# Shared-expert weight units copied into a contiguous DRAM scratch during attention and read from there by the FFN weight stream

A Trainium2 kernel in raw Bass, reviewed for correctness before it was run.

## The reference

~~~python
import numpy as np
import jax
import jax.numpy as jnp
def _softmax(x, axis=-1):
    return jax.nn.softmax(x, axis=axis)
def _gelu(x):
    return jax.nn.gelu(x, approximate=True)
def _silu(x):
    return jax.nn.silu(x)
def _sigmoid(x):
    return jax.nn.sigmoid(x)
def _layernorm(x, axis=-1, eps=1e-05):
    m = jnp.mean(x, axis=axis, keepdims=True)
    v = jnp.var(x, axis=axis, keepdims=True)
    return (x - m) / jnp.sqrt(v + eps)
def _scatter_add(tgt, idx, src, axis=0):
    return tgt.at[idx].add(src)
def _segment_sum(src, seg, n):
    return jax.ops.segment_sum(src, seg, n)
kernel_name = 'mk_flamingo_gated_d1_seqx_r4_1a95cb'
def setup_inputs(seed: int=0):
    np.random.seed(seed)
    _w = jnp.asarray
    def _rec_inputs():
        import jax
        import jax.numpy as jnp
        _rk = jax.random.key(seed)
        x = -0.0003929 + 0.9999 * jax.random.normal(jax.random.fold_in(_rk, 1), (8, 100, 512), jnp.float32)
        _lenS = 100 - jax.random.randint(jax.random.fold_in(_rk, 7), (8,), 0, max(1, 100 // 4) + 1, jnp.int32)
        _lenS2 = 361 - jax.random.randint(jax.random.fold_in(_rk, 8), (8,), 0, max(1, 361 // 4) + 1, jnp.int32)
        _ctx_1024P = jax.random.normal(jax.random.fold_in(_rk, 11), (8, 16, 256), jnp.float32)
        _ctx_1024c = jax.random.dirichlet(jax.random.fold_in(_rk, 511), 0.3 * jnp.ones((16,), jnp.float32), (8, 361))
        _ctx_1024t = jnp.einsum('bsk,bkd->bsd', _ctx_1024c, _ctx_1024P)
        _ctx_1024t = _ctx_1024t * jax.lax.rsqrt(jnp.mean(jnp.square(_ctx_1024t)) + 1e-12) * 0.953939
        ctx_1024 = -0.000494167 + 1.00018 * (_ctx_1024t + 0.3 * jax.random.normal(jax.random.fold_in(_rk, 611), (8, 361, 256), jnp.float32))
        _validS = jnp.arange(100)[None, :] < _lenS[:, None]
        _validS2 = jnp.arange(361)[None, :] < _lenS2[:, None]
        _causal = jnp.tril(jnp.ones((100, 100), dtype=bool))
        mask_BxS2_bf1 = jnp.ones((8, 361), dtype=bool)
        _g = jax.random.normal(jax.random.fold_in(_rk, 9001), (2, 1), jnp.float32)
        _g = jnp.sign(_g) * jnp.maximum(jnp.abs(_g), 1.0) + (_g == 0) * 1.0
        g_xattn = _g[0]
        g_ffn = _g[1]
        return (x, ctx_1024, mask_BxS2_bf1, g_xattn, g_ffn)
    x, ctx_1024, mask_BxS2_bf1, g_xattn, g_ffn = _rec_inputs()
    def _L0_xattn_setup():
        import jax, jax.numpy as jnp
        import numpy as np
        N_HEADS = 16
        N_KV_HEADS = 8
        HEAD_DIM = 128
        D_TEXT = 512
        D_VISION = 256
        GROUPS = N_HEADS // N_KV_HEADS
        key = jax.random.key(seed)
        ks = jax.random.split(key, 6)
        B, T_text, T_vis = (4, 512, 144)
        text_hidden = jax.random.normal(ks[0], (B, T_text, D_TEXT), dtype=jnp.float32)
        vision_tokens = jax.random.normal(ks[1], (B, T_vis, D_VISION), dtype=jnp.float32)
        vision_mask = jnp.ones((B, T_vis), dtype=bool)
        s = 0.02
        Wq = jax.random.normal(ks[2], (D_TEXT, N_HEADS * HEAD_DIM), dtype=jnp.float32) * s
        Wk = jax.random.normal(ks[3], (D_VISION, N_KV_HEADS * HEAD_DIM), dtype=jnp.float32) * s
        Wv = jax.random.normal(ks[4], (D_VISION, N_KV_HEADS * HEAD_DIM), dtype=jnp.float32) * s
        Wo = jax.random.normal(ks[5], (N_HEADS * HEAD_DIM, D_TEXT), dtype=jnp.float32) * s
        return {'text_hidden': text_hidden, 'vision_tokens': vision_tokens, 'vision_mask': vision_mask, 'Wq': Wq, 'Wk': Wk, 'Wv': Wv, 'Wo': Wo}
    _L0_xattn_all = _L0_xattn_setup()
    _L0_xattn_in = {k: v for k, v in _L0_xattn_all.items() if k in ('Wq', 'Wk', 'Wv', 'Wo')}
    del _L0_xattn_all
    def _L0_ffn_setup():
        import jax, jax.numpy as jnp
        import numpy as np
        HID = 512
        N_HEADS = 16
        N_KV = 16
        HEAD_DIM = HID // N_HEADS
        N_EXP = 8
        TOP_K = 2
        MOE_I = 352
        SH_I = 1408
        EPS = 1e-06
        ROPE_THETA = 1000000.0
        def _rms(x, w):
            v = jnp.mean(jnp.square(x), axis=-1, keepdims=True)
            return x * jax.lax.rsqrt(v + EPS) * w
        def _rope(q, k):
            S, D = (q.shape[1], q.shape[-1])
            inv = 1.0 / ROPE_THETA ** (jnp.arange(0, D, 2, dtype=jnp.float32) / D)
            freqs = jnp.arange(S, dtype=jnp.float32)[:, None] * inv[None, :]
            emb = jnp.concatenate([freqs, freqs], axis=-1)
            cos = jnp.cos(emb)[None, :, None, :]
            sin = jnp.sin(emb)[None, :, None, :]
            def rot(t):
                t1, t2 = (t[..., :D // 2], t[..., D // 2:])
                return jnp.concatenate([-t2, t1], axis=-1)
            return (q * cos + rot(q) * sin, k * cos + rot(k) * sin)
        key = jax.random.key(seed)
        ks = jax.random.split(key, 20)
        s = 0.02
        d = {'x': jax.random.normal(ks[0], (2, 256, HID), jnp.float32), 'w_ln1': jnp.ones((HID,), jnp.float32), 'wq': jax.random.normal(ks[1], (HID, N_HEADS * HEAD_DIM), jnp.float32) * s, 'bq': jnp.zeros((N_HEADS * HEAD_DIM,), jnp.float32), 'wk': jax.random.normal(ks[2], (HID, N_KV * HEAD_DIM), jnp.float32) * s, 'bk': jnp.zeros((N_KV * HEAD_DIM,), jnp.float32), 'wv': jax.random.normal(ks[3], (HID, N_KV * HEAD_DIM), jnp.float32) * s, 'bv': jnp.zeros((N_KV * HEAD_DIM,), jnp.float32), 'wo': jax.random.normal(ks[4], (N_HEADS * HEAD_DIM, HID), jnp.float32) * s, 'w_ln2': jnp.ones((HID,), jnp.float32), 'w_router': jax.random.normal(ks[5], (HID, N_EXP), jnp.float32) * s, 'w_gate_e': jax.random.normal(ks[6], (N_EXP, HID, MOE_I), jnp.float32) * s, 'w_up_e': jax.random.normal(ks[7], (N_EXP, HID, MOE_I), jnp.float32) * s, 'w_down_e': jax.random.normal(ks[8], (N_EXP, MOE_I, HID), jnp.float32) * s, 'w_sh_gate': jax.random.normal(ks[9], (HID, SH_I), jnp.float32) * s, 'w_sh_up': jax.random.normal(ks[10], (HID, SH_I), jnp.float32) * s, 'w_sh_down': jax.random.normal(ks[11], (SH_I, HID), jnp.float32) * s, 'w_sh_eg': jax.random.normal(ks[12], (HID, 1), jnp.float32) * s}
        return d
    _L0_ffn_all = _L0_ffn_setup()
    _L0_ffn_in = {k: v for k, v in _L0_ffn_all.items() if k in ('w_ln1', 'wq', 'bq', 'wk', 'bk', 'wv', 'bv', 'wo', 'w_ln2', 'w_router', 'w_gate_e', 'w_up_e', 'w_down_e', 'w_sh_gate', 'w_sh_up', 'w_sh_down', 'w_sh_eg')}
    del _L0_ffn_all
    return {'x': x, 'ctx_1024': ctx_1024, 'mask_BxS2_bf1': mask_BxS2_bf1, 'g_xattn': g_xattn, 'g_ffn': g_ffn, 'L0_xattn_Wq': _L0_xattn_in['Wq'], 'L0_xattn_Wk': _L0_xattn_in['Wk'], 'L0_xattn_Wv': _L0_xattn_in['Wv'], 'L0_xattn_Wo': _L0_xattn_in['Wo'], 'L0_ffn_w_ln1': _L0_ffn_in['w_ln1'], 'L0_ffn_wq': _L0_ffn_in['wq'], 'L0_ffn_bq': _L0_ffn_in['bq'], 'L0_ffn_wk': _L0_ffn_in['wk'], 'L0_ffn_bk': _L0_ffn_in['bk'], 'L0_ffn_wv': _L0_ffn_in['wv'], 'L0_ffn_bv': _L0_ffn_in['bv'], 'L0_ffn_wo': _L0_ffn_in['wo'], 'L0_ffn_w_ln2': _L0_ffn_in['w_ln2'], 'L0_ffn_w_router': _L0_ffn_in['w_router'], 'L0_ffn_w_gate_e': _L0_ffn_in['w_gate_e'], 'L0_ffn_w_up_e': _L0_ffn_in['w_up_e'], 'L0_ffn_w_down_e': _L0_ffn_in['w_down_e'], 'L0_ffn_w_sh_gate': _L0_ffn_in['w_sh_gate'], 'L0_ffn_w_sh_up': _L0_ffn_in['w_sh_up'], 'L0_ffn_w_sh_down': _L0_ffn_in['w_sh_down'], 'L0_ffn_w_sh_eg': _L0_ffn_in['w_sh_eg']}
def reference(x, ctx_1024, mask_BxS2_bf1, g_xattn, g_ffn, L0_xattn_Wq, L0_xattn_Wk, L0_xattn_Wv, L0_xattn_Wo, L0_ffn_w_ln1, L0_ffn_wq, L0_ffn_bq, L0_ffn_wk, L0_ffn_bk, L0_ffn_wv, L0_ffn_bv, L0_ffn_wo, L0_ffn_w_ln2, L0_ffn_w_router, L0_ffn_w_gate_e, L0_ffn_w_up_e, L0_ffn_w_down_e, L0_ffn_w_sh_gate, L0_ffn_w_sh_up, L0_ffn_w_sh_down, L0_ffn_w_sh_eg):
    import jax
    import jax.numpy as jnp
    def _L0_xattn_ref(text_hidden, vision_tokens, vision_mask, Wq, Wk, Wv, Wo):
        import jax, jax.numpy as jnp
        import numpy as np
        N_HEADS = 16
        N_KV_HEADS = 8
        HEAD_DIM = 128
        D_TEXT = 512
        D_VISION = 256
        GROUPS = N_HEADS // N_KV_HEADS
        B, T_text, _ = text_hidden.shape
        T_vis = vision_tokens.shape[1]
        scale = jnp.float32(np.sqrt(HEAD_DIM))
        q = (text_hidden @ Wq).reshape(B, T_text, N_HEADS, HEAD_DIM).transpose(0, 2, 1, 3)
        k = (vision_tokens @ Wk).reshape(B, T_vis, N_KV_HEADS, HEAD_DIM).transpose(0, 2, 1, 3)
        v = (vision_tokens @ Wv).reshape(B, T_vis, N_KV_HEADS, HEAD_DIM).transpose(0, 2, 1, 3)
        k = jnp.repeat(k, GROUPS, axis=1)
        v = jnp.repeat(v, GROUPS, axis=1)
        scores = jnp.einsum('bhtd,bhsd->bhts', q, k) / scale
        mask = vision_mask[:, None, None, :]
        scores = jnp.where(mask, scores, -jnp.inf)
        attn = jax.nn.softmax(scores, axis=-1)
        attn = jnp.nan_to_num(attn, nan=0.0)
        out = jnp.einsum('bhts,bhsd->bhtd', attn, v)
        out = out.transpose(0, 2, 1, 3).reshape(B, T_text, N_HEADS * HEAD_DIM)
        return out @ Wo
    def _L0_ffn_ref(x, w_ln1, wq, bq, wk, bk, wv, bv, wo, w_ln2, w_router, w_gate_e, w_up_e, w_down_e, w_sh_gate, w_sh_up, w_sh_down, w_sh_eg):
        import jax, jax.numpy as jnp
        import numpy as np
        HID = 512
        N_HEADS = 16
        N_KV = 16
        HEAD_DIM = HID // N_HEADS
        N_EXP = 8
        TOP_K = 2
        MOE_I = 352
        SH_I = 1408
        EPS = 1e-06
        ROPE_THETA = 1000000.0
        def _rms(x, w):
            v = jnp.mean(jnp.square(x), axis=-1, keepdims=True)
            return x * jax.lax.rsqrt(v + EPS) * w
        def _rope(q, k):
            S, D = (q.shape[1], q.shape[-1])
            inv = 1.0 / ROPE_THETA ** (jnp.arange(0, D, 2, dtype=jnp.float32) / D)
            freqs = jnp.arange(S, dtype=jnp.float32)[:, None] * inv[None, :]
            emb = jnp.concatenate([freqs, freqs], axis=-1)
            cos = jnp.cos(emb)[None, :, None, :]
            sin = jnp.sin(emb)[None, :, None, :]
            def rot(t):
                t1, t2 = (t[..., :D // 2], t[..., D // 2:])
                return jnp.concatenate([-t2, t1], axis=-1)
            return (q * cos + rot(q) * sin, k * cos + rot(k) * sin)
        B, S, H = x.shape
        h = _rms(x, w_ln1)
        q = (h @ wq + bq).reshape(B, S, N_HEADS, HEAD_DIM)
        k = (h @ wk + bk).reshape(B, S, N_KV, HEAD_DIM)
        v = (h @ wv + bv).reshape(B, S, N_KV, HEAD_DIM)
        q, k = _rope(q, k)
        rep = N_HEADS // N_KV
        if rep > 1:
            k = jnp.repeat(k, rep, axis=2)
            v = jnp.repeat(v, rep, axis=2)
        scores = jnp.einsum('bqhd,bkhd->bhqk', q, k) * HEAD_DIM ** (-0.5)
        causal = jnp.tril(jnp.ones((S, S), bool))
        scores = jnp.where(causal[None, None], scores, jnp.finfo(scores.dtype).min)
        attn = jax.nn.softmax(scores, axis=-1)
        ctx = jnp.einsum('bhqk,bkhd->bqhd', attn, v).reshape(B, S, N_HEADS * HEAD_DIM)
        x = x + ctx @ wo
        h = _rms(x, w_ln2).reshape(B * S, H)
        logits = h @ w_router
        probs = jax.nn.softmax(logits, axis=-1)
        top_w, top_i = jax.lax.top_k(probs, TOP_K)
        combine = jnp.sum(jax.nn.one_hot(top_i, N_EXP, dtype=h.dtype) * top_w[..., None], axis=1)
        g = jnp.einsum('th,ehi->eti', h, w_gate_e)
        u = jnp.einsum('th,ehi->eti', h, w_up_e)
        y = jnp.einsum('eti,eih->eth', jax.nn.silu(g) * u, w_down_e)
        routed = jnp.einsum('eth,te->th', y, combine)
        sh = jax.nn.silu(h @ w_sh_gate) * (h @ w_sh_up) @ w_sh_down
        sh = sh * jax.nn.sigmoid(h @ w_sh_eg)
        x = x + (routed + sh).reshape(B, S, H)
        return x
    x = x + jnp.tanh(g_xattn[0]) * _L0_xattn_ref(_layernorm(x, axis=-1), ctx_1024, mask_BxS2_bf1, L0_xattn_Wq, L0_xattn_Wk, L0_xattn_Wv, L0_xattn_Wo)
    x = x + jnp.tanh(g_ffn[0]) * _L0_ffn_ref(_layernorm(x, axis=-1), L0_ffn_w_ln1, L0_ffn_wq, L0_ffn_bq, L0_ffn_wk, L0_ffn_bk, L0_ffn_wv, L0_ffn_bv, L0_ffn_wo, L0_ffn_w_ln2, L0_ffn_w_router, L0_ffn_w_gate_e, L0_ffn_w_up_e, L0_ffn_w_down_e, L0_ffn_w_sh_gate, L0_ffn_w_sh_up, L0_ffn_w_sh_down, L0_ffn_w_sh_eg)
    return x
_drawn_inputs = setup_inputs
def setup_inputs(seed=0):
    import zlib
    import numpy as np
    out = dict(_drawn_inputs(seed))
    spreads = {'L0_ffn_w_ln1': (1.0, 0.2),
     'L0_ffn_bq': (0.0, 0.479),
     'L0_ffn_bk': (0.0, 0.8),
     'L0_ffn_bv': (0.0, 0.1),
     'L0_ffn_w_ln2': (1.0, 0.2)}
    factors = {'L0_xattn_Wq': 6.956, 'L0_xattn_Wk': 6.616}
    for name, (base, spread) in spreads.items():
        noise = np.random.default_rng([zlib.crc32(name.encode()), seed]).standard_normal(out[name].shape)
        drawn = base * np.exp(spread * noise) if base else spread * noise
        out[name] = jnp.asarray(drawn.astype(out[name].dtype))
    for name, factor in factors.items():
        out[name] = (out[name] * factor).astype(out[name].dtype)
    return out
~~~

## The kernel before

This version passed the check below.

Parts that the change does not touch are left out, as marked.

~~~python
from contextlib import ExitStack
from itertools import chain
import numpy as np
import concourse.bass as bass
from concourse import mybir
F = mybir.dt.float32
R = mybir.dt.float32r
BF = mybir.dt.bfloat16
U8 = mybir.dt.uint8
U32 = mybir.dt.uint32
I32 = mybir.dt.int32
ALU = mybir.AluOpType
ACT = mybir.ActivationFunctionType
AX = mybir.AxisListType.X
B, T, D = 8, 100, 512
S, C = 361, 256
SP = 362
NH, NKV, HD = 16, 8, 128
FH, FD = 16, 32
NE, EI = 8, 352
HB = 4
HT = HB * T
TT = B * T
KD = D // 128
CH = [(0, 128), (128, 128), (256, S - 256)]
NJ = 11
NB = 20
NP = 7
EC = [(0, 128), (128, 128), (256, EI - 256)]
XROWS = 2600
XW = D + NE + 1
TROWS = TT + 128
NS = HB * NKV
BIG = 2.0 ** 100
SB_START = 16512
SB_END = 229344
XS = float(1.0 / np.sqrt(np.float32(HD)))
FS = float(FD) ** -0.5
CONST = {"zero": 1, "eps": 3, "pad": 7, "causal": 10, "router": 11, "numbers": 19, "orders": 25, "split": 27}
ROUTE = {"order": 2, ("sg", 0): 5, "picks": 6, ("sg", 1): 8, "pad": 10, "eid": 11, "pos": 12, "idx": 13, "mine": 14}
SWAP = [(i + 16) % 32 for i in range(32)]
WO_AT = (NS - 6, NS, NS + 1, NS + 2)
AHEAD = {"x": 3, "f": 4, "e": 4}
SLOTS = {"x": 4, "f": 6, "e": 6}
class Region:
    def __init__(self, nc, start, end=SB_END):
        self.nc, self.at, self.end = nc, start, end
    def place(self, name, shape, dt=F):
        n = int(np.prod(shape[1:])) * {F: 4, R: 4, BF: 2, U8: 1, U32: 4, I32: 4}[dt]
        t = self.nc.alloc_sbuf_tensor_at(name, shape, dt, offset=self.at)
        self.at += (n + 31) // 32 * 32
        assert self.at <= self.end, (name, self.at, self.end)
        return t
    def ring(self, name, n, shape, dt=F):
        return [self.place(f"{name}{i}", shape, dt) for i in range(n)]
class Waiter:
    def __init__(self, eng):
        self.eng, self.met = eng, {}
    def wait_ge(self, semaphore, value):
        if self.met.get(id(semaphore), 0) < value:
            self.met[id(semaphore)] = value
            self.eng.wait_ge(semaphore, value)
def f32(ap):
    return ap.bitcast(F)
ROOT_TABLE = "natural_log_exp_and_others"
def steps_head():
    yield ("x_stat", 0, 0)
    yield ("x_stat", 0, 1)
    yield ("x_norm", 0, 0)
    yield ("x_stat", 0, 2)
    yield ("x_norm", 0, 1)
    yield ("x_stat", 0, 3)
    yield ("x_turn", 0, 0)
    yield ("fetch_x",)
    yield ("x_norm", 0, 2)
    yield ("x_turn", 0, 1)
    yield ("fetch_x",)
    yield ("x_norm", 0, 3)
    yield ("x_turn", 0, 2)
    yield ("fetch_x",)
    yield ("x_turn", 0, 3)
    yield ("ctx", 0)
    for n in range(2):
        yield ("fetch_x",)
        yield ("q", 0, n)
    yield ("constants",)
    for c in range(8):
        yield ("kv", c)
        yield ("fetch_x",)
        yield ("q", 0, 2 + c)
        if c in (3, 6):
            yield ("ct", c // 4)
            yield ("ctx", c // 4 + 1)
    yield ("causal",)
    for b in range(B):
        yield ("any", b)
        if b % 2:
            yield ("fetch_x",)
            yield ("q", 0, 10 + b // 2)
    for n in (14, 15):
        yield ("fetch_x",)
        yield ("q", 0, n)
    yield ("tanh",)
def wo_groups(half):
    return [[("fetch_x",), ("wo", half, u, f)] for u in range(1, 4) for f in range(KD)]
def norm_groups(half):
    out = []
    for i in range(HB + 2):
        out.append(([("x_stat", half, i)] if i < HB else []) + ([("x_norm", half, i - 1)] if 1 <= i <= HB else [])
                   + ([("x_turn", half, i - 2)] if i >= 2 else []))
    return out
# ... lines 112 to 144 left out
def up_groups(j, h, late=False):
    first, second = [("fetch",), ("gate", j, h)], [("fetch",), ("up", j, h)]
    if j == 0:
        return [first, second]
    hidden = [("hidden", j - 1, h)]
    return [first, second[:1] + hidden + second[1:]] if late else [first + hidden, second]
def down_groups(h):
    out = [[("fetch",), ("down", h, f, c)] for f in range(KD) for c in range(3)]
    out[0].insert(0, ("hidden", NJ - 1, h))
    return out
def steps_routed(s1):
# ... lines 156 to 175 left out
def steps_ffn():
# ... lines 177 to 238 left out
    yield ("moe1",)
    s0 = [g for j in range(1, NJ) for g in up_groups(j, 0, j == 1)]
    ep = epilogue_groups(1)
    for _ in range(9):
# ... lines 243 to 255 left out
    yield from take(s0)
    s1 = [g for j in range(NJ) for g in up_groups(j, 1)] + down_groups(1)
    yield from take(s1, 4)
    yield ("xload", 0)
# ... lines 260 to 263 left out
    yield ("sums",)
    yield from take(s1, len(s1) - 3)
    for b in range(B):
        yield ("final", b)
# ... lines 268 to 270 left out
def attention_jobs(half):
    b0, last = half * HB, half * HB + HB - 1
    steps = [(b, g) for b in range(b0, b0 + HB) for g in range(NKV)]
    out = [("k", b0, g) for g in range(3)]
    for i, (b, g) in enumerate(steps):
        if i + 3 < NS:
            out.append(("k", *steps[i + 3]))
        if b == b0 and g < 3:
            out.append(("v", b, 0, g))
        if 3 <= g <= 5:
            out.append(("v", b, 1, g - 3))
        if g == 1 and b > b0:
            out.append(("v", b, 0, 2))
        if b < last and g >= 6:
            out.append(("v", b + 1, 0, g - 6))
        if g == 5 and b + 2 <= last:
            out += [("ct", b + 2, k) for k in range(2)]
    return out
class Plan:
    def __init__(self):
# ... lines 291 to 294 left out
        for jobs in self.jobs:
            for at, key in enumerate(jobs):
                self.job[key], self.job_bank[key] = n + 1, 2 + at % 3
                n += 1
            self.job_end.append(n)
        self.ffn = list(steps_ffn())
        self.weights()
        self.banks()
        self.gates()
    def weights(self):
# ... lines 305 to 314 left out
        for s in self.ffn:
            if s[0] == "qk":
                f.append(signal("pe_qk"))
            elif s[0] == "vrow":
                f.append(signal("pe_fv", HB))
            elif s[:2] == ("vbat", 0):
                f += [("pe_fv", 2 * 8 + HB)] * KD
            elif s[0] == "po":
                f.append(signal("pe_po"))
            elif s[0] in ("gate", "up", "down"):
                self.value[s] = signal({"gate": "pe_gate", "up": "pe_up", "down": "pe_d"}[s[0]])
                f.append(self.value[s])
            elif s[0] in ("eg", "eu"):
                e += [(s[0], s[1], n) for n in range(2)]
# ... lines 329 to 335 left out
        for step in chain(steps_head(), more, steps_mid(), more, self.ffn):
            if step[0] == "kv":
                raws.append(step)
            elif step[0] in ("fetch", "fetch_x"):
                stream = "f" if step[0] == "fetch" else "x"
                if at[stream] < len(self.unit_done[stream]):
                    raws.append((stream, at[stream]))
                    at[stream] += 1
        self.raw, self.hi, self.lo, self.raw_lo = {}, {}, {}, []
        n_f = len(f)
        on_dve = range(n_f - 46, n_f)
        pool = dve = 0
        for n, key in enumerate(raws):
            self.raw[key] = n
            if key[0] == "kv":
                self.raw_lo.append(("dve_kv", key[1] + 1))
                continue
            self.hi[key] = len(self.hi) + 1
            if key[0] == "f" and key[1] in on_dve:
                dve += 1
                self.lo[key] = ("dve_w", dve)
            else:
                pool += 1
                self.lo[key] = ("pool_w", pool)
            self.raw_lo.append(self.lo[key])
        self.part_hi, self.part_lo = [], []
        count = {}
        for what, _, n in self.parts:
            self.part_hi.append(signal("act_e"))
            self.part_lo.append(signal("pool_e" if n == 0 and what != "ed" else "dve_e"))
    def banks(self):
        empty = {6: ("dve_x1", 7), 7: ("dve_x1", 8)}
# ... lines 368 to 372 left out
        def use(key, gone):
            nonlocal n
            bank = ring[n % len(ring)]
            self.bank[key], self.bank_free[key] = bank, empty[bank]
            empty[bank] = gone
            n += 1
        for s in self.ffn:
# ... lines 380 to 393 left out
            elif s[0] == "moe1":
                empty |= {0: ("act_fe", 32), 1: ("act_fe", 32), 2: ("act_fe", 32), 5: ("act_fe", 32), 3: ("act_ft", 16), 4: ("dve_cx", 8)}
                n, ring = 0, list(range(8))
            elif s[0] == "gate":
                gone = signal("act_th")
                use(s, gone if s[2] else signal("dve_silu"))
            elif s[0] == "up":
                use(s, signal("dve_gu"))
            elif s[0] == "down" and s[3] == 0:
# ... lines 403 to 417 left out
    def gates(self):
        self.tile = {}
        for s in self.ffn:
            if s[0] == "gate":
                self.tile[s[1:]] = len(self.tile)
def flamingo_kernel(nc, x, ctx_in, mask, g_x, g_f, Wq, Wk, Wv, Wo, w_ln1, wq, b_q, wk, b_k, wv, b_v, wo,
                    w_ln2, w_router, w_gate, w_up, w_down, sh_gate, sh_up, sh_down, sh_eg,
                    c_id, c_causal, c_cos, c_sin, s_x1, s_comb, out):
    top = ExitStack()
    plan = Plan()
    handles = {}
    def sem(name):
        if name not in handles:
            handles[name] = top.enter_context(nc.semaphore(name))
        return handles[name]
    banks = [top.enter_context(nc.psum_tensor(f"bank{i}", [128, 512], F)) for i in range(8)]
    P_ = Region(nc, SB_START)
# ... lines 435 to 457 left out
    Z = P_.place("Z", [T, B, D])
# ... lines 459 to 471 left out
    A_ = Region(nc, work0)
# ... lines 473 to 477 left out
    for i in range(2):
        PTh.append(A_.place(f"PTh{i}", [128, 3, 2 * T], R))
        PTl.append(A_.place(f"PTl{i}", [128, 3, 2 * T], R))
    SC = A_.ring("SC", 3, [T, 2, S])
    mx = A_.ring("mx", 3, [T, 4, 2])
    C_ = Region(nc, work0)
    YT = C_.place("YT", [128, KD, HT])
    XR = C_.place("XR", [T, HB, D])
    X = C_.place("X", [T, HB, D])
    XTh = C_.place("XTh", [128, KD, HT], R)
    XTl = C_.place("XTl", [128, KD, HT], R)
    F_ = Region(nc, ffn0, work0)
# ... lines 490 to 493 left out
    PQ = []
    for h in range(2):
# ... lines 496 to 500 left out
        if h == 0:
            PQ = F_.ring("PQ", 2, [128, 3, HT])
# ... lines 503 to 507 left out
    WR = F_.place("WR", [128, KD, 10])
    WRh = F_.place("WRh", [128, KD, 10], R)
    WRl = F_.place("WRl", [128, KD, 10], R)
    L = F_.place("L", [T, HB, 10])
# ... lines 512 to 517 left out
    LT = F_.place("LT", [10, HT])
# ... lines 519 to 530 left out
    mine = F_.place("mine", [T, B, NE])
    posf = F_.place("posf", [T, 2, B])
    idx = F_.place("idx", [T, 2, B], U32)
    weight = F_.place("weight", [128, NB])
    target = F_.place("target", [128, NB], U32)
    spot = F_.place("spot", [128, 1])
    io20 = F_.place("io20", [128, NB, NE])
    past = F_.place("past", [128, NB, NE])
    eidf = F_.place("eidf", [128, NB])
    eid = F_.place("eid", [128, NB], I32)
    E_ = Region(nc, work0 + 4 * (KD * HT + HB * D))
    ln1b = E_.place("ln1b", [T, D])
    HR = E_.ring("HR", 3, [T, XW])
    ring["f"] = E_.ring("wf", 6, [128, 2, 4, 128], R)
    y1 = E_.at
    PF = E_.ring("PF", 4, [T, 4, T])
    PTf = E_.ring("PTf", 6, [T, 4, T])
    YTf = Region(nc, work0).place("YTf", [128, KD, HT])
    H2 = Region(nc, ffn0, mid0)
    H2h, H2l = [None, None], [None, None]
    spare0 = H2.at
    H2h[0] = H2.place("H2h0", [128, KD, HT], R)
    H2h[1] = H2.place("H2h1", [128, KD, HT], R)
    spare1 = H2.at
    H2l[0] = H2.place("H2l0", [128, KD, HT], R)
    H2l[1] = H2.place("H2l1", [128, KD, HT], R)
    D0 = Region(nc, mid0, half1)
    HDh = D0.place("HDh", [128, NJ, HT], R)
    HDl = D0.place("HDl", [128, NJ, HT], R)
    TM = D0.ring("TM", 2, [128, HT])
    yo = D0.ring("yo", 2, [128, D])
    Y = Region(nc, work0 + 4 * KD * HT + 992).place("Y", [128, KD, HT])
    ring["e"] = Region(nc, half1, after1).ring("we", 6, [128, 2, 2 * EI], R)
    Q_ = Region(nc, y1)
    eraw = Q_.ring("eraw", 6, [128, 2 * EI])
    begun = Q_.place("begun", [128, NB, NE])
    metas = Q_.place("metas", [128, NB, NE + 1])
    S0 = Region(nc, spare0, spare0 + 4 * KD * HT)
    S1 = Region(nc, spare1, spare1 + 4 * KD * HT)
    XTeh = [S0.place("XTe0h", [128, KD, 128], R), S0.place("XTe1h", [128, KD, 128], R)]
    XTel = [S0.place("XTe0l", [128, KD, 128], R), S1.place("XTe1l", [128, KD, 128], R)]
    XB = S1.ring("XB", 2, [128, D])
    A2 = Region(nc, F_.at, work0 + 4 * KD * HT + 992)
    TE = A2.ring("TE", 2, [128, 3 * 128])
    ATh = A2.ring("ATh", 2, [128, 3, 128], R)
    ATl = A2.ring("ATl", 2, [128, 3, 128], R)
    sums = Region(nc, half1, after1).place("sums", [T, B, D])
    s_rows = nc.dram_tensor("s_rows", (XROWS, XW), F, kind="Internal").ap()
    s_sum = nc.dram_tensor("s_sum", (TROWS, D), F, kind="Internal").ap()
    def kpn(w):
        return w.rearrange("(k p) n -> p k n", p=128)
    def rows4(t):
        return t[:, :, :].rearrange("p a b -> p (a b)").rearrange("p (k n) -> p k n", k=2)
    def flat(t):
        return t.rearrange("p a b -> p (a b)")
    def by_batch(ap):
        return ap.rearrange("p (b t) -> p b t", t=T)
    wo_v = Wo.rearrange("(n p) f -> p n f", p=128)
    expert_in = {"eg": w_gate.rearrange("e (p k) n -> e p k n", k=KD), "eu": w_up.rearrange("e (p k) n -> e p k n", k=KD)}
    def x_source(u):
        at = u % 32
        if at < NH:
            return [(lambda t: t[:, :, :], kpn(Wq)[:, :, at * 128:(at + 1) * 128])]
        k, f = divmod(at - NH, KD)
        return [(lambda t: t[:, :, :], wo_v[:, 4 * k:4 * k + 4, f * 128:(f + 1) * 128])]
    f_uses = []
    for s in plan.ffn:
        if s[0] in ("qk", "po"):
            w = (wq if s[2] < 4 else wk) if s[0] == "qk" else wo
            m = s[2] % 4
            f_uses.append([(lambda t: t[:, :, :], kpn(w)[:, :, m * 128:(m + 1) * 128])])
        elif s[0] == "vrow" or s[:2] == ("vbat", 0):
            for k in ([s[1]] if s[0] == "vrow" else range(KD)):
                f_uses.append([(lambda t: t[:, :, :].rearrange("p a b -> p (a b)"), wv[k * 128:(k + 1) * 128, :])])
        elif s[0] in ("gate", "up"):
            w, j = sh_gate if s[0] == "gate" else sh_up, s[1]
            f_uses.append([(lambda t: t[:, :, :], kpn(w)[:, :, j * 128:(j + 1) * 128])])
        elif s[0] == "down":
            _, h, f, c = s
            v = sh_down.rearrange("(j p) f -> p j f", p=128)[:, :, f * 128:(f + 1) * 128]
            a, n = ((0, 4), (4, 4), (8, 3))[c]
            f_uses.append([(lambda t, n=n: t[:, 0:n, :], v[:, a:a + n, :])])
    def source(stream, u):
        return x_source(u) if stream == "x" else f_uses[u]
    raw_total = [0] * 4
    raw_value = {}
    for key, r in sorted(plan.raw.items(), key=lambda kv: kv[1]):
        raw_total[r % 4] += 16 * (1 if key[0] == "kv" else len(source(*key)))
        raw_value[key] = raw_total[r % 4]
    n_units = {"x": 64, "f": len(f_uses), "e": len(plan.parts)}
    assert len(f_uses) == len(plan.unit_done["f"]), (len(f_uses), len(plan.unit_done["f"]))
    def weights(stream, u):
        return ring[stream][u % SLOTS[stream]]
    def part_shape(u):
        what, _, n = plan.parts[u]
        return (EC[n][1], D) if what == "ed" else (128, 2 * EI)
    row_slot = [(2 * B + b) % 3 for b in range(B)]
    rows_stored = [32 * sum(1 for a in range(b + 1) if row_slot[a] == row_slot[b]) for b in range(B)]
    score_bank = [banks[0], banks[1], banks[2], banks[5]]
    def batch_slice(b):
        return slice(b % HB * T, (b % HB + 1) * T)
    def step_index(b, g):
        return b * NKV + g
    def sync_program(eng):
        sp = Waiter(eng)
        fetched = {"x": 0, "f": 0, "e": 0}
        def load(key, pieces):
            r = plan.raw[key]
            if r >= 4:
                name, value = plan.raw_lo[r - 4]
                sp.wait_ge(sem(name), value)
            for view, src in pieces:
                eng.dma_start(view(raw[r % 4]), src).then_inc(sem(f"dma_raw{r % 4}"), 16)
        def fetch(stream):
            u = fetched[stream]
            if u < n_units[stream]:
                load((stream, u), source(stream, u))
                fetched[stream] = u + 1
        def key_value_weights(c):
            cs = slice(c % 4 * 256, (c % 4 + 1) * 256)
            load(("kv", c), [(rows4, kpn(Wk if c < 4 else Wv)[:, :, cs])])
        expert = {}
        asked = {"f": 0, "e": 0}
        def load_part():
            u = fetched["e"]
            if u == n_units["e"]:
                return
            fetched["e"] = u + 1
            what, i, n = plan.parts[u]
            if i not in expert:
                sp.wait_ge(sem("dve_route"), ROUTE["eid"])
                expert[i] = eng.value_load(eid[0:1, i:i + 1], min_val=0, max_val=NE - 1)
            if u >= SLOTS["e"]:
                name, value = plan.part_lo[u - SLOTS["e"]]
                sp.wait_ge(sem(name), value)
            else:
                sp.wait_ge(sem("pe_po"), 2 * KD)
            e = bass.ds(expert[i], 1)
            if what == "ed":
                o, rows = EC[n]
                dst, src = eraw[u % 6][0:rows, 0:D], w_down[e, o:o + rows, :].rearrange("e p n -> (e p) n")
            else:
                dst = eraw[u % 6][:, :].rearrange("p (k n) -> p k n", k=2)
                src = expert_in[what][e, :, 2 * n:2 * n + 2, :].rearrange("e p k n -> (e p) k n")
            eng.dma_start(dst, src).then_inc(sem(f"dma_er{u % 6}"), 16)
        def x_load_block(i):
            if i >= 2:
                return
            for b in range(B - 3, B):
                sp.wait_ge(sem(f"dma_sc{row_slot[b]}"), rows_stored[b])
            sp.wait_ge(sem("pe_up"), NJ)
            eng.dma_start(XB[i % 2][:, :], s_rows[i * 128:(i + 1) * 128, 0:D]).then_inc(sem(f"dma_xb{i % 2}"), 16)
        def store(b):
            if b < HB:
                sp.wait_ge(sem("dve_fin"), b + 1)
            else:
                sp.wait_ge(sem("dve_sr"), b + 1)
            eng.dma_start(out[b], Z[:, b, :]).then_inc(sem("dma_out"), 16)
        def zero_rows():
            sp.wait_ge(sem("pool_const"), CONST["zero"])
            v, z = s_rows.rearrange("(p r) d -> p (r d)", p=T), flat(Z[:, HB:B, :])
            n = XROWS // T * XW
            for o in range(0, n, HB * D):
                w = min(HB * D, n - o)
                eng.dma_start(v[:, o:o + w], z[:, 0:w]).then_inc(sem("dma_zero"), 16)
            eng.dma_start(s_sum[TT:TT + 64, :], Z[0:64, HB, :]).then_inc(sem("dma_zero"), 16)
            eng.dma_start(s_sum[TT + 64:TROWS, :], Z[0:64, HB, :]).then_inc(sem("dma_zero"), 16)
        for i in (1, 3):
            eng.dma_start(X[:, i, :], x[i]).then_inc(sem(f"dma_x{i}"), 16)
        for name, *a in steps_head():
            if name == "fetch_x":
                fetch("x")
            elif name == "kv":
                key_value_weights(*a)
        zero_rows()
        for _ in range(KD):
            fetch("x")
        for name, *a in steps_mid():
            if name == "fetch_x":
                fetch("x")
        for _ in range(KD):
            fetch("x")
        for name, *a in plan.ffn:
            if name == "fetch_x":
                fetch("x")
            elif name == "fetch":
                ahead = 3 if fetched["x"] == n_units["x"] else 1
                while fetched["f"] < min(asked["f"] + ahead, n_units["f"]):
                    fetch("f")
                asked["f"] += 1
            elif name == "fetch_e":
                while fetched["e"] < asked["e"] + 5 and fetched["e"] < n_units["e"]:
                    load_part()
                asked["e"] += 1
            elif name == "xload":
                x_load_block(*a)
            elif name == "srow" and a[0] == 1:
                if a[1] == 0:
                    for b in range(HB):
                        store(b)
                store(HB + a[1])
        sp.wait_ge(sem("dma_out"), 16 * B)
    def scalar_program(eng):
        act = Waiter(eng)
        fetched = {"x": 0, "f": 0, "e": 0}
        own = [0]
        def inverse_root(o, var, eps):
            own[0] += 1
            eng.activation(o, var, ACT.Ln, bias=eps).then_inc(sem("act_own"), 1)
            act.wait_ge(sem("act_own"), own[0])
            return eng.activation(o, o, ACT.Exp, scale=-0.5)
        def fetch(stream):
            u = fetched[stream]
            if u == n_units[stream]:
                return
            fetched[stream] = u + 1
            key = (stream, u)
            r = plan.raw[key]
            act.wait_ge(sem(f"dma_raw{r % 4}"), raw_value[key])
            if u >= SLOTS[stream]:
                name, value = plan.unit_done[stream][u - SLOTS[stream]]
                act.wait_ge(sem(name), value)
            eng.activation(weights(stream, u)[:, 0, :, :], raw[r % 4][:, :, :], ACT.Copy).then_inc(sem("act_w"), 1)
        def fetch_part():
            u = fetched["e"]
            if u == n_units["e"]:
                return
            fetched["e"] = u + 1
            if plan.part_hi[u][0] != "act_e":
                return
            rows, n = part_shape(u)
            act.wait_ge(sem(f"dma_er{u % 6}"), 16 * (u // 6 + 1))
            if u >= SLOTS["e"]:
                name, value = plan.unit_done["e"][u - SLOTS["e"]]
                act.wait_ge(sem(name), value)
            eng.activation(weights("e", u)[0:rows, 0, 0:n], eraw[u % 6][0:rows, 0:n], ACT.Copy).then_inc(sem("act_e"), 1)
        def key_value_weights(c):
            wh = WKh if c < 4 else WVh
            cs = slice(c % 4 * 256, (c % 4 + 1) * 256)
            r = plan.raw["kv", c]
            act.wait_ge(sem(f"dma_raw{r % 4}"), raw_value["kv", c])
            eng.activation(wh[:, :, cs], rows4(raw[r % 4]), ACT.Copy).then_inc(sem("act_kv"), 1)
        def x_load(half):
            for i in range(HB) if half else (0, 2):
                eng.dma_start(X[:, i, :], x[half * HB + i]).then_inc(sem(f"dma_x{i}"), 16)
        def x_root(half, i):
            b = half * HB + i
            act.wait_ge(sem("dve_var"), b + 1)
            act.wait_ge(sem("pool_const"), CONST["eps"])
            inverse_root(rs[:, b:b + 1], mv[:, b, 1:2], eps1[:, 0:1]).then_inc(sem("act_root"), 1)
        def x_turn(half, i):
            act.wait_ge(sem("pe_xt"), half * HB + i + 1)
# ... lines 783 to 819 left out
        def attention(half):
# ... lines 821 to 829 left out
            def v_tile(b, hv, c):
                j, n = plan.job["v", b, hv, c], CH[c][1]
                act.wait_ge(sem("pe_j"), j)
                if b > b0:
                    act.wait_ge(sem("pe_o"), step_index(b - 1, 4 * hv + 3) + 1)
                bank = banks[plan.job_bank["v", b, hv, c]]
                vs = slice(hv * 512, (hv + 1) * 512)
# ... lines 837 to 850 left out
            for i in range(NS + 3):
                live = i < NS
                b, g = steps[i] if live else (None, None)
                if 2 <= i <= NS + 1:
                    t = half * NS + i - 2
                    act.wait_ge(sem("pe_pt"), 2 * t + 1)
                    if t >= 2:
                        act.wait_ge(sem("pe_o"), t - 1)
                    eng.activation(flat(PTh[t % 2][:, 0:2, :]), banks[5][:, 0:4 * T], ACT.Copy).then_inc(sem("act_pt"), 1)
                    n = CH[2][1]
# ... lines 861 to 877 left out
                if i >= 3:
                    bo, go = steps[i - 3]
                    t = half * NS + i - 3
                    act.wait_ge(sem("pe_o"), t + 1)
                    src = banks[7][:, 0:2 * T].rearrange("p (h q) -> p h q", h=2)
                    eng.activation(QOh[:, 2 * go:2 * go + 2, batch_slice(bo)], src, ACT.Copy).then_inc(sem("act_o"), 1)
# ... lines 884 to 892 left out
        def xr_load(half):
            act.wait_ge(sem("pe_o"), NS * (half + 1))
            eng.dma_start(XR[:, :, :], x.rearrange("b t d -> t b d")[:, half * HB:(half + 1) * HB, :]).then_inc(sem("dma_xr"), 16)
        def wo_tile(half, u, f):
# ... lines 897 to 914 left out
        def ffn_constants():
# ... lines 916 to 918 left out
            act.wait_ge(sem("pool_const"), CONST["router"])
            eng.dma_start(WR[:, :, 0:NE], kpn(w_router)).then_inc(sem("dma_wr"), 16)
            eng.dma_start(WR[:, :, NE:NE + 1], kpn(sh_eg), allow_slow_non_contiguous=True).then_inc(sem("dma_wr"), 16)
        def qk(h, n):
            at = 8 * h + n
# ... lines 924 to 974 left out
        def esoft(h):
            act.wait_ge(sem("dve_pr"), h + 1)
            eng.activation(pr[:, :, :], pr[:, :, :], ACT.Exp).then_inc(sem("act_pe"), 1)
            eng.activation(L[:, :, NE:NE + 1], L[:, :, NE:NE + 1], ACT.Tanh, scale=0.5).then_inc(sem("act_sg"), 1)
        def gate(j, h):
            n = plan.tile[j, h]
            name, value = plan.value["gate", j, h]
            act.wait_ge(sem(name), value)
            if n >= 2:
                act.wait_ge(sem("dve_hd"), n - 1)
            bank = banks[plan.bank["gate", j, h]]
            if h:
                e = eng.activation(TM[n % 2][:, :], bank[:, 0:HT], ACT.Silu)
# ... lines 988 to 1062 left out
        for name, *a in steps_mid():
            if name == "x_load":
                act.wait_ge(sem("pe_o"), NS)
                x_load(*a)
            elif name == "xr":
# ... lines 1068 to 1087 left out
        for name, *a in plan.ffn:
# ... lines 1089 to 1092 left out
            elif name == "ln1":
                act.wait_ge(sem("pe_o"), 2 * NS)
                eng.dma_start(ln1b[:, :], bass.AP(w_ln1.tensor, 0, [[0, T], [1, D]])).then_inc(sem("dma_ln1"), 16)
            elif name == "xr":
# ... lines 1097 to 1126 left out
            elif name == "moe1":
                act.wait_ge(sem("pe_po"), 2 * KD)
            elif name == "gate":
                gate(*a)
            elif name == "hidden":
                hidden(*a)
# ... lines 1133 to 1146 left out
    def vector_program(eng):
# ... lines 1148 to 1313 left out
        def rope(h, n):
# ... lines 1315 to 1320 left out
            dve.wait_ge(sem("pool_cos"), at + 1)
            dst = QT[h] if n < 4 else KT[h]
            eng.tensor_tensor(dst[:, n % 4, :], p[:, 1, :], p[:, 2, :], ALU.add).then_inc(sem("dve_rope"), 1)
        def v_row(k):
            if k < KD - 1:
# ... lines 1326 to 1431 left out
        def rank():
# ... lines 1433 to 1450 left out
            dve.wait_ge(sem("dve_route"), ROUTE["pos"])
            for c, s in enumerate((sel1, sel2)):
                chained(eng.tensor_tensor(mine[:, :, :], pos[:, :, :], s[:, :, :], ALU.mult))
                chained(eng.tensor_reduce(posf[:, c, :], mine[:, :, :], AX, ALU.add))
# ... lines 1455 to 1468 left out
        def meta():
# ... lines 1470 to 1475 left out
            eng.tensor_reduce(weight[:, :], begun[:, :, :], AX, ALU.add).then_inc(sem("dve_meta"), 1)
        def gate(j, h):
            n = plan.tile[j, h]
            dve.wait_ge(sem("act_th"), n + 1)
            if h:
                return
            tm, bank = TM[n % 2][:, :], banks[plan.bank["gate", j, h]]
            stt(tm, tm, 1.0, bank[:, 0:HT], ALU.add, ALU.mult).then_inc(sem("dve_silu"), 1)
        def up(j, h):
            n = plan.tile[j, h]
            name, value = plan.value["up", j, h]
            dve.wait_ge(sem(name), value)
            if h == 0:
                dve.wait_ge(sem("dve_silu"), n + 1)
            tm, bank = TM[n % 2][:, :], banks[plan.bank["up", j, h]]
            eng.tensor_tensor(tm, bank[:, 0:HT], tm, ALU.mult).then_inc(sem("dve_gu"), 1)
        def hidden(j, h):
# ... lines 1493 to 1540 left out
        for name, *a in steps_mid():
            if name == "x_load":
                dve.wait_ge(sem("pe_o"), NS)
            elif name == "x_stat":
                x_stat(*a)
# ... lines 1546 to 1557 left out
        attention(1)
        dve.wait_ge(sem("pe_o"), 2 * NS)
        for name, *a in plan.ffn:
            if name == "fetch":
# ... lines 1562 to 1599 left out
            elif name == "moe1":
                dve.wait_ge(sem("pe_po"), 2 * KD)
            elif name == "gate":
                gate(*a)
            elif name == "up":
                up(*a)
            elif name == "hidden":
                hidden(*a)
# ... lines 1608 to 1627 left out
    def pool_program(eng):
# ... lines 1629 to 1696 left out
        def rows(b):
# ... lines 1698 to 1700 left out
            for c in range(2):
                eng.indirect_dma_start(s_rows, bass.IndirectOffsetOnAxis(ap=idx[:, c, b:b + 1], axis=0), HR[(2 * B + b) % 3][:, :],
                                       None).then_inc(sem(f"dma_sc{row_slot[b]}"), 16)
        def give(i):
# ... lines 1705 to 1707 left out
            if i:
                pool.wait_ge(sem("dma_add"), 16 * i)
            eng.indirect_dma_start(s_sum, bass.IndirectOffsetOnAxis(ap=target[:, i:i + 1], axis=0), yo[i % 2][:, :], None,
                                   compute_op=ALU.add).then_inc(sem("dma_add"), 16)
        def load_sums():
# ... lines 1713 to 1734 left out
        attention(1)
        pool.wait_ge(sem("pe_o"), 2 * NS)
        for name, *a in plan.ffn:
            if name == "fetch_x":
# ... lines 1739 to 1760 left out
    def tensor_program(eng):
# ... lines 1762 to 1798 left out
        def turn_context(b, k, bank):
            for c, (o, n) in enumerate(CH):
                e = eng.transpose(bank[:, o:o + n], craw[0:n, c, k * 128:(k + 1) * 128], ident[0:n, 0:n])
            return e
# ... lines 1803 to 1812 left out
        def attention(half):
# ... lines 1814 to 1853 left out
            for i in range(NS + 3):
# ... lines 1855 to 1866 left out
                if 2 <= i <= NS + 1:
# ... lines 1868 to 1871 left out
                    else:
                        pe.wait_ge(sem("dve_xt"), HB * (half + 1))
                        pe.wait_ge(sem("dve_ct"), 4 * (half + 1))
                    for c, (o, n) in enumerate(CH):
                        for h in range(2):
                            dst = banks[5][:, (2 * c + h) * T:(2 * c + h + 1) * T] if c < 2 else banks[6][0:n, h * T:(h + 1) * T]
                            e = eng.transpose(dst, SC[t % 3][:, h, o:o + n], ident[0:T, 0:T])
                        if c > 0:
                            e.then_inc(sem("pe_pt"), 1)
# ... lines 1881 to 1889 left out
                if i >= 3:
# ... lines 1891 to 1899 left out
                    ph, pl = PTh[t % 2], PTl[t % 2]
                    for c, (_, n) in enumerate(CH):
                        e = mm3(banks[7][:, 0:2 * T], Vh[0:n, c, gs], Vl[0:n, c, gs], ph[0:n, c, :], pl[0:n, c, :],
                                c == 0, c == 2)
                    e.then_inc(sem("pe_o"), 1)
                if live:
                    if b < last and g >= 6:
# ... lines 1907 to 1973 left out
        def v_batch(i):
# ... lines 1975 to 1979 left out
            pe.wait_ge(sem("dve_ht"), B)
            for k, ((name, value), w) in enumerate(v_units):
                pe.wait_ge(sem(name), value)
                e = mm3(bank[0:T, :], HTh[1][:, k, ts], HTl[1][:, k, ts], flat(w[:, 0, :, :]), flat(w[:, 1, :, :]),
# ... lines 1984 to 2072 left out
        def gate_up(name, j, h):
# ... lines 2074 to 2076 left out
            for k in range(KD):
                e = mm3(bank[:, 0:HT], w[:, 0, k, :], w[:, 1, k, :], H2h[h][:, k, :], H2l[h][:, k, :], k == 0, k == KD - 1)
            e.then_inc(sem("pe_gate" if name == "gate" else "pe_up"), 1)
        def down(h, f, c):
            w = unit("f")
# ... lines 2082 to 2084 left out
            for jj in range(n):
                j = a + jj
                pe.wait_ge(sem("dve_hd"), plan.tile[j, h] + 1)
                e = mm3(bank[:, 0:HT], w[:, 0, jj, :], w[:, 1, jj, :], HDh[:, j, :], HDl[:, j, :], j == 0, j == NJ - 1)
            e.then_inc(sem("pe_d"), 1)
        def rank():
# ... lines 2091 to 2096 left out
            for b in range(B - 1):
                later = B - 1 - b
                src = picks[:, b:b + 1, :].broadcast_to([T, later, NE])
                dst = bank[0:T, (b + 1) * NE:n].rearrange("p (b e) -> p b e", e=NE)
                e = mm(dst, ones[:, 0:T], src, False, b == B - 2)
            e.then_inc(sem("pe_rank"), 1)
        def part():
# ... lines 2104 to 2131 left out
        def expert_down(i):
            bank = free_bank(("ed", i))
            pe.wait_ge(sem("dve_ea"), i + 1)
            for c, (_, n) in enumerate(EC):
                w = part()
                e = mm3(bank[:, :], ATh[i % 2][0:n, c, :], ATl[i % 2][0:n, c, :], w[0:n, 0, 0:D], w[0:n, 1, 0:D], c == 0, c == 2)
# ... lines 2138 to 2165 left out
        for name, *a in plan.ffn:
# ... lines 2167 to 2188 left out
            elif name == "esoft":
                esoft(*a)
            elif name in ("gate", "up"):
                gate_up(name, *a)
            elif name == "down":
# ... lines 2194 to 2223 left out
_INS = ['x', 'ctx_1024', 'mask_BxS2_bf1', 'g_xattn', 'g_ffn', 'L0_xattn_Wq', 'L0_xattn_Wk', 'L0_xattn_Wv',
# ... lines 2225 to 2227 left out
def _constants():
# ... lines 2229 to 2236 left out
    return {'c_id': ident, 'c_causal': causal, 'c_cos': np.ascontiguousarray(np.tile(cos, (4, 1))),
            'c_sin': np.ascontiguousarray(np.tile(sin, (4, 1)))}
def kernel(**inputs):
# ... lines 2240 to 2245 left out
    for name in _INS:
# ... lines 2247 to 2250 left out
        args.append(nc.dram_tensor(f"in_{name}_dram", a.shape, _mybir.dt.from_np(a.dtype), kind="ExternalInput").ap())
    for name, a in _constants().items():
        arrays[f"in_{name}_dram"] = a
        args.append(nc.dram_tensor(f"in_{name}_dram", a.shape, _mybir.dt.from_np(a.dtype), kind="ExternalInput").ap())
    for name, shape in (("s_x1", (B, T, D)), ("s_comb", (2, NE + 1, HT))):
        args.append(nc.dram_tensor(name, shape, F, kind="Internal").ap())
    args.append(nc.dram_tensor("out_0_dram", (B, T, D), F, kind="ExternalOutput").ap())
# ... lines 2258 to 2261 left out
~~~

## The change

The shared-expert gate, up and down weights are read twice, once per half, as strided blocks with 512-byte runs. This version rearranges them once into an internal DRAM tensor `s_unit`, one contiguous block per streamed unit. DRAM-to-DRAM copies on the sync queue do this while the first attention half runs and that queue is mostly idle. At most three copies are in flight at a time, and the FFN's "f" stream then fetches its gate, up and down units from `s_unit` after all copies have landed.

~~~diff
--- before.py
+++ after.py
@@ -39,8 +39,9 @@
 CONST = {"zero": 1, "eps": 3, "pad": 7, "causal": 10, "router": 11, "numbers": 19, "orders": 25, "split": 27}
 ROUTE = {"order": 2, ("sg", 0): 5, "picks": 6, ("sg", 1): 8, "pad": 10, "eid": 11, "pos": 12, "idx": 13, "mine": 14}
 SWAP = [(i + 16) % 32 for i in range(32)]
 WO_AT = (NS - 6, NS, NS + 1, NS + 2)
+DOWN_ROWS = ((0, 4), (4, 4), (8, 3))
 AHEAD = {"x": 3, "f": 4, "e": 4}
 SLOTS = {"x": 4, "f": 6, "e": 6}
 class Region:
     def __init__(self, nc, start, end=SB_END):
@@ -592,8 +593,17 @@
         if at < NH:
             return [(lambda t: t[:, :, :], kpn(Wq)[:, :, at * 128:(at + 1) * 128])]
         k, f = divmod(at - NH, KD)
         return [(lambda t: t[:, :, :], wo_v[:, 4 * k:4 * k + 4, f * 128:(f + 1) * 128])]
+    s_unit = nc.dram_tensor("s_unit", (2 * NJ + 3 * KD, 128, 4, 128), F, kind="Internal").ap()
+    unit_parts = []
+    for j in range(NJ):
+        for w in (sh_gate, sh_up):
+            unit_parts.append((s_unit[len(unit_parts)], kpn(w)[:, :, j * 128:(j + 1) * 128]))
+    for f in range(KD):
+        for a, n in DOWN_ROWS:
+            v = sh_down.rearrange("(j p) f -> p j f", p=128)[:, a:a + n, f * 128:(f + 1) * 128]
+            unit_parts.append((s_unit[len(unit_parts), :, 0:n, :], v))
     f_uses = []
     for s in plan.ffn:
         if s[0] in ("qk", "po"):
             w = (wq if s[2] < 4 else wk) if s[0] == "qk" else wo
@@ -602,15 +612,13 @@
         elif s[0] == "vrow" or s[:2] == ("vbat", 0):
             for k in ([s[1]] if s[0] == "vrow" else range(KD)):
                 f_uses.append([(lambda t: t[:, :, :].rearrange("p a b -> p (a b)"), wv[k * 128:(k + 1) * 128, :])])
         elif s[0] in ("gate", "up"):
-            w, j = sh_gate if s[0] == "gate" else sh_up, s[1]
-            f_uses.append([(lambda t: t[:, :, :], kpn(w)[:, :, j * 128:(j + 1) * 128])])
+            f_uses.append([(lambda t: t[:, :, :], s_unit[2 * s[1] + (s[0] == "up")])])
         elif s[0] == "down":
             _, h, f, c = s
-            v = sh_down.rearrange("(j p) f -> p j f", p=128)[:, :, f * 128:(f + 1) * 128]
-            a, n = ((0, 4), (4, 4), (8, 3))[c]
-            f_uses.append([(lambda t, n=n: t[:, 0:n, :], v[:, a:a + n, :])])
+            a, n = DOWN_ROWS[c]
+            f_uses.append([(lambda t, n=n: t[:, 0:n, :], s_unit[2 * NJ + 3 * f + c, :, 0:n, :])])
     def source(stream, u):
         return x_source(u) if stream == "x" else f_uses[u]
     raw_total = [0] * 4
     raw_value = {}
@@ -694,8 +702,14 @@
                 w = min(HB * D, n - o)
                 eng.dma_start(v[:, o:o + w], z[:, 0:w]).then_inc(sem("dma_zero"), 16)
             eng.dma_start(s_sum[TT:TT + 64, :], Z[0:64, HB, :]).then_inc(sem("dma_zero"), 16)
             eng.dma_start(s_sum[TT + 64:TROWS, :], Z[0:64, HB, :]).then_inc(sem("dma_zero"), 16)
+        def lay_out_units():
+            sp.wait_ge(sem("pe_o"), 2)
+            for n, (dst, src) in enumerate(unit_parts):
+                if n >= 3:
+                    sp.wait_ge(sem("dma_unit"), 16 * (n - 2))
+                eng.dma_start(dst, src).then_inc(sem("dma_unit"), 16)
         for i in (1, 3):
             eng.dma_start(X[:, i, :], x[i]).then_inc(sem(f"dma_x{i}"), 16)
         for name, *a in steps_head():
             if name == "fetch_x":
@@ -704,8 +718,9 @@
                 key_value_weights(*a)
         zero_rows()
         for _ in range(KD):
             fetch("x")
+        lay_out_units()
         for name, *a in steps_mid():
             if name == "fetch_x":
                 fetch("x")
         for _ in range(KD):
@@ -713,8 +728,9 @@
         for name, *a in plan.ffn:
             if name == "fetch_x":
                 fetch("x")
             elif name == "fetch":
+                sp.wait_ge(sem("dma_unit"), 16 * len(unit_parts))
                 ahead = 3 if fetched["x"] == n_units["x"] else 1
                 while fetched["f"] < min(asked["f"] + ahead, n_units["f"]):
                     fetch("f")
                 asked["f"] += 1
~~~

## The check

The check is the build for the chip, then a run in the instruction-level simulator with its race detector on. The run must end, and the outputs must be finite and agree with the reference within bounds. The ways it can end:

A. it passes
B. a data race: two accesses to the same memory (SBUF, PSUM or DRAM) that nothing orders, a PSUM bank conflict among them
C. a semaphore race: a wait that different increments can meet, or an increment or clear that is not ordered with a wait and can change what the wait sees
D. deadlock or hang: instructions wait on each other for ever, whether the build finds the cycle, the simulator stops, or the run times out
E. NaN or inf turns up in an output or on the way
F. wrong values: finite, but they differ from the reference by more than the check allows
G. a read of memory that was never written or still holds another tile's data, or an access out of bounds
H. the build refuses the kernel: no space, an operand or instruction that the hardware rules do not allow, or a check of the builder such as low-precision accumulation
I. the chip stops the program with an error

## The review, before the run

**Order of layout and reads of `s_unit`.** The only writers are the copies in `lay_out_units`, and the only readers are `fetch("f")` loads for gate, up and down. Both are issued by sync. Before any "f" load, the program runs `sp.wait_ge(sem("dma_unit"), 16 * len(unit_parts))`. There are 2·11 + 3·4 = 34 parts, so this waits for 544. All 34 increments of 16 are needed to reach that value, so it means every byte has landed. The `Waiter` does not drop it, because the largest value met earlier is 16·31 = 496. There is no data race on `s_unit`.

**Indices and shapes.** Parts are appended as gate j and up j at 2j and 2j+1. The reader uses `2 * s[1] + (s[0] == "up")`, which matches. Down parts follow at 22 + 3f + c, in the same f-then-chunk order as the reader's `2 * NJ + 3 * f + c`. Each gate or up block is [128, 4, 128] on both sides. Each down block is [128, n, 128] with n = 4, 4, 3, and the reader takes only `0:n`, so no unwritten DRAM is read. The lambda binds `n=n`. Values are bit-identical fp32 copies, so numerics do not move.

**Loads and raw slots.** `f_uses` keeps one piece per unit, so `raw_total` and `raw_value` are unchanged. The staging buffers, their `dma_raw` semaphores and the `raw_lo` gates are untouched.

**Deadlock.** `sp.wait_ge(sem("pe_o"), 2)` blocks sync early in attention(0). By then sync has issued the 19 head `fetch_x` loads and 4 more, units 0 to 22. The four `WO_AT` points in attention fit those last four units, 19 to 22. Later x loads are needed only from `steps_mid`. Nothing that leads to `pe_o` = 2 waits for a later sync load, and the copies depend on no engine once that value is reached. No cycle is visible.

**Build rules.** Another `Internal` DRAM tensor is allocated like `s_rows` and `s_sum`. The copies are same-dtype, with 512-byte source runs and 512 of them per full unit, far below any descriptor limit. One more semaphore is added. No SBUF or PSUM is touched.

**The throttle on `dma_unit`.** This is the place that deserves the least trust:

`if n >= 3: sp.wait_ge(sem("dma_unit"), 16 * (n - 2))`

At n = 3 sync waits for 16 while copies 0, 1 and 2 are all in flight and all add to `dma_unit`. Up to 48 counts may arrive, and nothing orders the three completions. The 16 can come from copy 0, copy 1, copy 2, or a mixture of their per-engine increments. At n = 4 the wait is for 32 with copies 0 to 3 possibly outstanding, and so on to n = 33.

The Trainium skill's "DMA: Bandwidth & Descriptors" page says completion is not FIFO per issuing engine. It also says that with two DMAs in flight on one semaphore, a partial count does not identify which one landed. Sharing the sync queue therefore does not order the increments.

No data depends on these intermediate waits, because the destinations are disjoint and the final wait is for the full total. Output values would therefore be right. A detector that asks which increments met each wait would still find several candidates.

The surrounding code avoids this pattern. Staging uses `dma_raw{r % 4}`, expert loads use `dma_er{u % 6}`, row stores use one semaphore per slot, and x loads use `dma_x{i}`. Each visible reuse follows consumption of the previous load. `dma_out` has several DMAs in flight but is waited on only at its full total. No visible line of the version that passed waits for a partial count with several DMAs outstanding, so its pass does not vouch for this one.

The remaining way to pass is that the simulator treats DMAs of one queue as completing in order, or checks only memory accesses.

Chances: A 0.21, B 0.03, C 0.69, D 0.03, E 0.00, F 0.01, G 0.01, H 0.02, I 0.00.

Forecast: C

## The result

The version failed with a semaphore race.

~~~text
SemaphoreRace: SP (I-303) waits for semaphore $111 dma_unit >= 16, which can be met by SP (I-299) (incremented it to 16) and also by SP (I-301) (incremented it to 48): on hardware the wait may pass after either.
~~~

## The repair

A later version passed the same check. Against the failing version:

~~~diff
--- before.py
+++ after.py
@@ -701,20 +701,20 @@
             for o in range(0, n, HB * D):
                 w = min(HB * D, n - o)
                 eng.dma_start(v[:, o:o + w], z[:, 0:w]).then_inc(sem("dma_zero"), 16)
             eng.dma_start(s_sum[TT:TT + 64, :], Z[0:64, HB, :]).then_inc(sem("dma_zero"), 16)
             eng.dma_start(s_sum[TT + 64:TROWS, :], Z[0:64, HB, :]).then_inc(sem("dma_zero"), 16)
         def lay_out_units():
             sp.wait_ge(sem("pe_o"), 2)
             for n, (dst, src) in enumerate(unit_parts):
                 if n >= 3:
-                    sp.wait_ge(sem("dma_unit"), 16 * (n - 2))
-                eng.dma_start(dst, src).then_inc(sem("dma_unit"), 16)
+                    sp.wait_ge(sem(f"dma_unit{n % 3}"), 16 * (n // 3))
+                eng.dma_start(dst, src).then_inc(sem(f"dma_unit{n % 3}"), 16)
         for i in (1, 3):
             eng.dma_start(X[:, i, :], x[i]).then_inc(sem(f"dma_x{i}"), 16)
         for name, *a in steps_head():
             if name == "fetch_x":
                 fetch("x")
             elif name == "kv":
                 key_value_weights(*a)
         zero_rows()
         for _ in range(KD):
@@ -723,19 +723,20 @@
         for name, *a in steps_mid():
             if name == "fetch_x":
                 fetch("x")
         for _ in range(KD):
             fetch("x")
         for name, *a in plan.ffn:
             if name == "fetch_x":
                 fetch("x")
             elif name == "fetch":
-                sp.wait_ge(sem("dma_unit"), 16 * len(unit_parts))
+                for i in range(3):
+                    sp.wait_ge(sem(f"dma_unit{i}"), 16 * len(range(i, len(unit_parts), 3)))
                 ahead = 3 if fetched["x"] == n_units["x"] else 1
                 while fetched["f"] < min(asked["f"] + ahead, n_units["f"]):
                     fetch("f")
                 asked["f"] += 1
             elif name == "fetch_e":
                 while fetched["e"] < asked["e"] + 5 and fetched["e"] < n_units["e"]:
                     load_part()
                 asked["e"] += 1
             elif name == "xload":
~~~

## Which parts matter

Each of these was run through the same check:

- only the part of the repair at lines 710 to 711 (from `sp.wait_ge(sem("dma_unit"), 16 * (n - 2))`) of the failing version: deadlocked ("DeadlockException: Deadlock detected! / simulate(): machine quiescent with 54 timeline(s) still parked — deadlock: /   core 0 I-10920: parked on DeviceAcquire { device: Engine { engine: PE, component: WAIT_STAGE }, role: OTHER, parts: DeviceParts { mask: 65535, mode: 0 } }")
- only the part of the repair at lines 732 to 732 (from `sp.wait_ge(sem("dma_unit"), 16 * len(unit_parts))`) of the failing version: failed with a semaphore race, as before

## Why

**The lines.** In `lay_out_units` all 34 copies add to one semaphore: `eng.dma_start(dst, src).then_inc(sem("dma_unit"), 16)`. The throttle in front of them is `if n >= 3: sp.wait_ge(sem("dma_unit"), 16 * (n - 2))`.

**How the message arises.** The message names a wait for `dma_unit >= 16`. Only the trip n = 3 waits for 16, since 16 · (3 − 2) = 16. The later throttle waits ask for 32 up to 496, and the final wait asks for 544. So I-303 is the wait of n = 3.

At that point sync has issued copies 0, 1 and 2 with no wait on `dma_unit` between them. Together they can raise the semaphore to 48. In the simulated run I-299 brought it to 16 and I-301 brought it to 48.

Nothing orders the completions, so the threshold of 16 may be reached by a different copy than the one the simulator finished first. Being issued from the same engine does not help. The Trainium skill's page "DMA: Bandwidth & Descriptors" states that completion is not first-in, first-out per issuing engine. The same reasoning fits the trips n = 4 to 33, but the tool reported only the first.

**What the repair does.** It has two parts that go together.

- Lines 710 to 711 give copy n the semaphore `dma_unit{n % 3}` and wait for `16 * (n // 3)`. Before copy n is issued, exactly n // 3 copies have been issued on that semaphore. The wait therefore asks for everything outstanding there, and only the completion of copy n − 3 can meet it. For n = 33, `dma_unit0` must reach 176 after 11 copies. This removes the race.
- Line 732 moves the final wait to the three new semaphores. They receive 12, 11 and 11 copies, so the totals are 192, 176 and 176.

**What the runs of parts show.** With only lines 710 to 711 repaired the program deadlocked. In code order, the copies in `lay_out_units` come first and then raise only `dma_unit0` to `dma_unit2`. Later, at the first `fetch` of `plan.ffn`, sync waits for `dma_unit` to reach 544, and no instruction raises that semaphore any more. Sync issues no "f" load, and the engines that need those weights stop. This is a wait without a producer, not a cycle. The printed deadlock text names one instruction parked on acquiring the PE's WAIT_STAGE and shows no semaphore, so this chain is read from the code.

With only line 732 repaired, the race stayed as before, because the throttle was unchanged. That mix also waits finally on semaphores that nothing increments, but the race is what was reported.

So lines 710 to 711 remove the fault, and line 732 is the companion that keeps the count consistent. It does not remove the race.

**Cure or silence.** The repair is a real cure of the throttle's meaning. The limit of three copies in flight now rests on named copies instead of a sum that can mix increments of several copies.

The rest of the change has nothing to do with the failure: the layout of `s_unit`, its indices and the rewritten `f_uses` stand unchanged in the version that passed.

**Not settled.** Whether the checker would have flagged every later trip is not shown. Dropping the throttle and keeping one semaphore with the wait for 544 would also leave no partial wait; not run.

## On a chip

Probably only the checker objects to this instance. The destinations are disjoint and every read of `s_unit` follows the wait for the full 544, so a throttle wait met early would only blur the limit of three copies in flight. This rests on the code and on the skill's DMA page, which says that only the full count shows that all data has landed; nothing was run on a chip.

## The review in hindsight

The review was right in both letter and cause. The deciding step was to count what could be outstanding at the first throttle wait: "At n = 3 sync waits for 16 while copies 0, 1 and 2 are all in flight and all add to `dma_unit`. Up to 48 counts may arrive". The tool's message gives the same threshold of 16 and the same top value of 48.

A second useful step was to keep data safety apart from semaphore safety. The review showed that the wait for 544 protects every read of `s_unit`, and still held the partial waits to be at fault. The comparison with `dma_raw{r % 4}` and `dma_er{u % 6}` pointed at the pattern that the repair later adopted.

The review left one way to pass: that the simulator treats DMAs of one queue as completing in order, or checks only memory accesses. The run closed it.

## What to carry to other kernels

When a change adds a limit on DMAs in flight, count at each wait how many of them may still be adding to that semaphore. If the wait asks for less than the sum of all increments issued so far, different copies may be able to meet it unless earlier waits order their completions; being issued by one engine does not order them.
Give each in-flight slot its own semaphore, or wait on a shared one only at its full total, and check that every wait asks for all that was issued on it so far, unless earlier waits order the completions. Move the final wait to the new semaphores in the same edit: the run that changed only the throttle's wait and the copies' increments deadlocked.
